# A change to a kernel

A Trainium2 kernel in raw Bass. Each change is traced through the code before it is run; then its result is given, and at the end why.

## The inputs

From the reference program:

~~~python
kernel_name = 'mk_cond_seq_d1_seqx_r2_6d04ed'
~~~

The reference program's inputs, by name, type and shape:

~~~text
x: float32 [16, 512, 512]
cond_1024: float32 [16, 512]
L0_cond_ln1_w: float32 [512]
L0_cond_ln1_b: float32 [512]
L0_cond_ln2_w: float32 [512]
L0_cond_ln2_b: float32 [512]
L0_cond_wq: float32 [512, 512]
L0_cond_bq: float32 [512]
L0_cond_wk: float32 [512, 512]
L0_cond_bk: float32 [512]
L0_cond_wv: float32 [512, 512]
L0_cond_bv: float32 [512]
L0_cond_wo: float32 [512, 512]
L0_cond_bo: float32 [512]
L0_cond_wt_attn: float32 [512, 1024]
L0_cond_bt_attn: float32 [1024]
L0_cond_wt_ffn: float32 [512, 1024]
L0_cond_bt_ffn: float32 [1024]
L0_cond_w1: float32 [512, 2048]
L0_cond_b1: float32 [2048]
L0_cond_w2: float32 [2048, 512]
L0_cond_b2: float32 [512]
~~~

## The kernel

This version passes the check below. Parts that the changes do not touch are left out, as marked.

~~~python
from contextlib import ExitStack
import concourse.bass as bass
from concourse import mybir
ALU = mybir.AluOpType
ACT = mybir.ActivationFunctionType
AX = mybir.AxisListType
F32 = mybir.dt.float32
F32R = mybir.dt.float32r
P = 128
HI, LO = 0, 1
PASSES = [(HI, HI), (HI, LO), (LO, HI)]
Q_LO, Q_HI, K_HI, K_LO = range(4)
STACK_PARTS = [slice(Q_HI, K_HI + 1), slice(Q_LO, K_HI + 1, 2), slice(Q_HI, K_LO + 1, 2)]
EPS = 1e-5
DMA = 16
def r(ap):
    return ap.bitcast(F32R)
def wait(eng, sem, value):
    if isinstance(value, int) and value <= 0:
        return
    eng.wait_ge(sem, value)
def is_batch(b, n):
    return isinstance(b, int) and b == n
def waits(eng, met, *pairs):
    for _, value in pairs:
        if not isinstance(value, int):
            eng.compute_val(value)
    eng.wait_ge(met, 1)
    for sem, value in pairs:
        wait(eng, sem, value)
def conditioned_layer(nc, x, cond, ln1_w, ln1_b, ln2_w, ln2_b, wq, bq, wk, bk, wv, bv, wo, bo,
                      wt_attn, bt_attn, wt_ffn, bt_ffn, w1, b1, w2, b2, attn_out, out):
    NB, T, D = x.shape
    F = w1.shape[1]
    HD = 32
    NH = D // HD
    TT = T // P
    KD = D // P
    KF = F // P
    HG = P // HD
    NG = NH // HG
    RING = 8
    SUB = 4
    VW = 2 * HD + 1
    SCALE = float(HD) ** -0.5
    assert TT == SUB and KD == SUB and NG == SUB and NH == 16 and T == 512 and D == 512
# ... lines 47 to 55 left out
    with ExitStack() as whole:
        def sb(ctx, name, shape):
            return ctx.enter_context(nc.sbuf_tensor(name, shape, F32))
        def sem(name):
            return whole.enter_context(nc.semaphore(name))
        ident = sb(whole, "ident", [P, P])
        vec = sb(whole, "vec", [P, n_vec])
        mod = sb(whole, "mod", [P, 2, 2, KD, NB])
# ... lines 64 to 70 left out
        xt = sb(whole, "xt", [P, T])
        xnT = sb(whole, "xnT", [P, 2, KD, T])
        staging = sb(whole, "staging", [P, 4, T])
        res = [staging]
        bo_b = sb(whole, "bo_b", [P, D])
        ps = [whole.enter_context(nc.psum_tensor(f"ps{i}", [P, 512], F32)) for i in range(8)]
        part1 = ExitStack()
        w_at = {n: sb(part1, f"w_{n}", [P, 2, KD, D]) for n in ("q", "k", "v", "o")}
        scratch = ExitStack()
# ... lines 80 to 87 stand in the diff
        vec_landed, cond_landed = sem("vec_landed"), sem("cond_landed")
        wt_landed = [sem(f"wt_landed{i}") for i in range(2)]
        w_landed = {n: sem(f"w_landed_{n}") for n in w_at}
        ident_zero, ident_done, half_done = sem("ident_zero"), sem("ident_done"), sem("half_done")
        vec_turned, vec_done, cond_turned, condT_done = sem("vec_turned"), sem("vec_done"), sem("cond_turned"), sem("condT_done")
        t_ready, t_copied, mod_ready, mod_step = sem("t_ready"), sem("t_copied"), sem("mod_ready"), sem("mod_step")
        w_hi_done, w_lo_done = sem("w_hi_done"), sem("w_lo_done")
# ... lines 95 to 101 left out
        def moments_and_rows(pool, bb, sems, rows_in, rows_out):
            mv, moments, rs, z = sems
            waits(pool, half_done, (mv, TT * (bb + 1)))
            pool.tensor_scalar(neg_mean[:], mean_var[:, :, 0], -1.0, 0.0, ALU.mult, ALU.add).then_inc(moments, 1)
            pool.tensor_scalar(var_eps[:], mean_var[:, :, 1], EPS, 1.0, ALU.add, ALU.mult).then_inc(moments, 1)
            wait(pool, moments, 2 * (bb + 1))
            pool.tensor_tensor(rstd[:], var_eps[:], minus_half[:], ALU.pow).then_inc(rs, 1)
            waits(pool, half_done, (rs, bb + 1))
            for i in range(TT):
# ... lines 111 to 116 stand in the diff
                sp.dma_start(cond_rows[:], cond).then_inc(cond_landed, DMA)
                for i, w in enumerate((wt_attn, wt_ffn)):
                    sp.dma_start(wt_raw[i][:], w.rearrange("(k p) n -> p k n", p=P)).then_inc(wt_landed[i], DMA)
                    if i == 0:
                        for name, v in VECS:
                            n = v.shape[0] // P
                            sp.dma_start(vec_rows[col[name]:col[name] + n, :],
                                         v.rearrange("(r c) -> r c", c=P)).then_inc(vec_landed, DMA)
                sp.dma_start(xz[:], x_v[0:1].rearrange("o p t d -> (o p) t d")).then_inc(x_landed, DMA)
                for n, w in (("k", wk), ("q", wq), ("v", wv), ("o", wo)):
                    sp.dma_start(w_raw[n][:], w.rearrange("(k p) n -> p k n", p=P)).then_inc(w_landed[n], DMA)
                sp.wait_ge(w_lo_done, 4)
            @block.gpsimd
            def _(pool):
                pool.memset(ident[:], 0.0).then_inc(ident_zero, 1)
                pool.wait_ge(ident_zero, 1)
                pool.affine_select(out=ident[:], in_=ident[:], compare_op=ALU.not_equal, fill=1.0, base=0,
# ... lines 134 to 139 stand in the diff
                pe.wait_ge(cond_landed, DMA)
                for k in range(KD):
                    last = pe.transpose(ps[1][:, k * NB:(k + 1) * NB], cond_rows[:, k * P:(k + 1) * P],
                                        ident[0:NB, 0:NB])
                last.then_inc(cond_turned, 1)
                pe.wait_ge(condT_done, 1)
                for i in range(2):
                    pe.wait_ge(wt_landed[i], DMA)
                    for h in range(2):
                        for k in range(KD):
                            last = pe.matmul(ps[2 + 2 * i + h][0:NB, :], condT[:, k, :], wt_raw[i][:, k, h * D:(h + 1) * D],
                                             start=(k == 0), stop=(k == KD - 1))
                        last.then_inc(t_ready, 1)
                    if i == 0:
                        pe.wait_ge(vec_landed, DMA * len(VECS))
                        pe.transpose(ps[0][:, 0:n_vec], vec_rows[:], ident[0:n_vec, 0:n_vec]).then_inc(vec_turned, 1)
                    pe.wait_ge(t_copied, 2 * (i + 1))
                    for m in range(2 * KD):
                        last = pe.transpose(ps[6 + i][:, m * NB:(m + 1) * NB], t_rows[:, i, m * P:(m + 1) * P],
                                            ident[0:NB, 0:NB])
                    last.then_inc(mod_ready, 1)
            @block.scalar
            def _(act):
                for n in ("k", "q", "v", "o"):
                    act.wait_ge(w_landed[n], DMA)
# ... lines 165 to 174 stand in the diff
                        dve.tensor_copy(t_rows[:, i, h * D:(h + 1) * D], ps[2 + 2 * i + h][0:NB, :]).then_inc(t_copied, 1)
                def modulation(i):
# ... lines 177 to 196 stand in the diff
                dve.wait_ge(vec_turned, 1)
                dve.tensor_copy(vec[:], ps[0][:, 0:n_vec]).then_inc(vec_done, 1)
                dve.wait_ge(vec_done, 1)
                dve.wait_ge(x_landed, DMA)
                for i in range(TT):
                    dve.bn_stats(stats[:, i, :], xz[:, i, :]).then_inc(stats_done, 1)
# ... lines 203 to 217 stand in the diff
        p_lo = sb(part1, "p_lo", [P, 4, T])
        u_sb = sb(part1, "u_sb", [VW, 2, T])
        halves = sb(part1, "halves", [P, 2, 2, T])
        recip_b = sb(part1, "recip_b", [P, T])
        rows = sb(part1, "rows", [P, T])
        sums = sb(part1, "sums", [HG * 16, T // 16])
# ... lines 224 to 230 stand in the diff
        UNITS = [("k", 0, 2, whole_slot(0)), ("q", 0, 2, whole_slot(1)), ("v", 0, 2, whole_slot(2)),
                 ("v", 0, 3, whole_slot(3)), ("k", 0, 3, whole_slot(4)), ("q", 0, 3, whole_slot(5)),
                 ("o", -1, 0, [24, 25, 26]), ("o", -1, 1, [27, 28, 29]), ("o", -1, 2, [30, 31, 32]),
# ... lines 234 to 236 left out
        EVACUATED_AT = {i: subs[-1] + 1 for i, (_, _, _, subs) in enumerate(UNITS)}
        EVACUATED_AT[13] = 53
# ... lines 239 to 245 stand in the diff
                    45: [(1, 0)], 47: [(1, 1)], 48: [(1, 2)], 49: [(1, 3)],
                    57: [(1, 4)], 58: [(1, 5)], 60: [(1, 6)]}
        st_ready, exp_done, split_done, av_done = sem("st_ready"), sem("exp_done"), sem("split_done"), sem("av_done")
        s_ready, max_done = sem("s_ready"), sem("max_done")
        neg_turned, neg_copied = sem("neg_turned"), sem("neg_copied")
        neg_landed = [sem(f"neg_landed{i}") for i in range(2)]
        u_copied, halves_added, normed = sem("u_copied"), sem("halves_added"), sem("normed")
        halves_landed = [sem(f"halves_landed{i}") for i in range(2)]
        sum_landed = [sem(f"sum_landed{i}") for i in range(2)]
        recip_done, recip_row_landed, recip_b_landed = sem("recip_done"), sem("recip_row_landed"), sem("recip_b_landed")
# ... lines 256 to 258 left out
        stack_landed = [sem(f"stack_landed{i}") for i in range(RING)]
# ... lines 260 to 268 left out
        def bank_freed(b, live, i):
            freed = {"k": qk_lo, "q": qk_lo, "v": v_lo, "o": y_copied}
            j, back = i - 2, 0
            while True:
# ... lines 273 to 275 left out
                if isinstance(b, int):
                    if b - back < -1:
                        return freed[kind], 0
                    if not 0 <= b - back + rel < NB:
# ... lines 280 to 282 left out
        def turn_bank_freed(b, i):
            freed = {"neg": neg_copied, "x": xt_copied}
            j, back = i - 1, 0
            while True:
# ... lines 287 to 289 left out
                if isinstance(b, int):
                    if b - back < -1:
                        return freed[kind], 0
                    if not 0 <= b - back + rel < NB:
# ... lines 294 to 296 left out
        def passes(eng, one_pass):
# ... lines 298 to 300 left out
            with eng.Fori(2, NB - 1) as b:
                one_pass(b, {-1, 0, 1})
            one_pass(NB - 1, {-1, 0})
            one_pass(NB, {-1})
        def lagging(tau, lag):
            u = tau - lag
            return (0 if u >= 0 else -1), (u % 64) // SUB, u % SUB
        ones_done = sem("ones_done")
# ... lines 309 to 319 stand in the diff
                    if part == 0:
                        wait(pe, *bank_freed(b, None, i))
                    if kind in "qk":
                        if kind == "k" and n == 0:
                            wait(pe, xn_lo, KD * bb + part + 1)
                        for j, (a, c) in enumerate(PASSES):
                            last = pe.matmul(bank[:], r(w_at[kind][:, a, part, n * P:(n + 1) * P]),
                                             r(xnT[:, c, part, :]), start=(part == 0 and j == 0),
                                             stop=(part == KD - 1 and j == 2))
                        if part == KD - 1:
                            last.then_inc(qk_ready, 1)
                    elif kind == "v":
                        half, tile = n // 2, 2 * (n % 2) + part // 2
                        o = bank[:, (part // 2) * 256:(part // 2) * 256 + 256]
                        for k in (2 * (part % 2), 2 * (part % 2) + 1):
                            for j, (a, c) in enumerate(PASSES):
                                last = pe.matmul(o, r(xnT[:, a, k, tile * P:(tile + 1) * P]),
                                                 r(w_at["v"][:, c, k, half * 256:half * 256 + 256]),
                                                 start=(k == 0 and j == 0), stop=(k == KD - 1 and j == 2))
                        if part == 3:
                            last.then_inc(v_ready, 1)
                    else:
                        for m in range(4 * part, 4 * part + 4):
                            g, j = m // 3, m % 3
                            a, c = PASSES[j]
                            if n == 0 and j == 0:
                                wait(pe, attn_lo, NG * bb + g + 1)
                            last = pe.matmul(bank[:], r(attnT[:, a, g, n * P:(n + 1) * P]),
                                             r(w_at["o"][:, c, g, :]), start=(m == 0), stop=(m == 11))
                        if part == 2:
                            last.then_inc(o_ready, 1)
                def attend(b, live, tau):
                    rel, h, kt = lagging(tau, 3)
                    if rel in live:
# ... lines 354 to 359 left out
                        pe.matmul(U[0:VW, :], r(v_op[:, kt, h, :]), r(p_hi[:, kt, :]),
                                  start=(kt == 0), stop=False)
# ... lines 362 to 367 stand in the diff
                            n = 64 * b + tau
# ... lines 369 to 384 stand in the diff
                            if tau in subs and rel in live:
                                project(b, i, subs.index(tau))
                        for i, (at, kind, rel, n) in enumerate(TURNS):
                            if at != tau or rel not in live:
                                continue
# ... lines 390 to 398 stand in the diff
                                for q in range(TT):
                                    last = pe.transpose(TR[:, q * P:(q + 1) * P], xz[:, q, n * P:(n + 1) * P], ident[:])
                                last.then_inc(x_turned, 1)
                        if s != 2:
                            attend(b, live, tau)
                        if is_batch(b, NB) and tau in FIRST_TURN_AT:
                            f = FIRST_TURN_AT[tau]
                            wait(pe, fz_done, TT)
                            wait(pe, neg_copied, 8 * NB)
                            wait(pe, ft_copied, f)
                            for q in range(TT):
                                last = pe.transpose(TR[:, q * P:(q + 1) * P], xz[:, q, f * P:(f + 1) * P], ident[:])
                            last.then_inc(f_turned, 1)
                passes(pe, one_pass)
            @block.scalar
            def _(act):
                def evacuate(b, i):
                    kind, rel, n, _ = UNITS[i]
                    bank, bb = G[i % 2], b + rel
                    if kind in "qk":
                        wait(act, qk_ready, unit_index(kind, bb, n) + 1)
                        if kind == "k":
                            for j in range(HG):
                                wait(act, stack_landed[(n + 1) % 2 * HG + j], 3 * DMA * (2 * bb + (n + 1) // 2))
                        part, bias = (K_HI, col["bk"]) if kind == "k" else (Q_HI, col["bq"])
                        act.activation(r(staging[:, part, :]), bank[:], ACT.Identity,
                                       bias=vec[:, bias + n:bias + n + 1]).then_inc(qk_hi, 1)
                    elif kind == "v":
# ... lines 427 to 429 left out
                        act.activation(r(v_op[:, k:k + 2, h:h + 8, 0:HD]),
                                       bank[:].rearrange("p (k h e) -> p k h e", k=2, h=8), ACT.Copy).then_inc(v_hi, 1)
                    else:
                        wait(act, o_ready, 4 * bb + n + 1)
                        wait(act, y_stored[n % 2], DMA * (2 * bb + n // 2))
                        act.activation(y_sb[:, n % 2, :], bank[:], ACT.Copy).then_inc(y_copied, 1)
                def one_pass(b, live):
                    for tau in range(64):
                        t, s = tau // SUB, tau % SUB
                        if 0 in live:
                            n = 64 * b + tau
                            wait(act, st_ready, n + 1)
                            wait(act, av_done, n - 3)
                            act.activation(r(p_hi[:, tau % 4, :]), ST[tau % 2][:], ACT.Exp, scale=SCALE)
                        if s == 2:
                            rel, h = (0, t - 1) if t >= 1 else (-1, NH - 1)
                            if rel in live:
                                bb = b + rel
                                wait(act, av_done, 64 * bb + SUB * h + 4)
                                wait(act, halves_landed[h % 2], 2 * DMA * (8 * bb + h // 2))
                                wait(act, sum_landed[h % 2], DMA * (8 * bb + h // 2))
                                act.activation(u_sb[:, h % 2, :], U[0:VW, :], ACT.Copy).then_inc(u_copied, 1)
                        if 0 in live:
                            wait(act, split_done, n - 1)
                            act.activation(p_full[:, tau % 2, :], ST[tau % 2][:], ACT.Exp,
                                           scale=SCALE).then_inc(exp_done, 1)
                        for at, kind, rel, n in TURNS:
                            if kind == "neg" and at + 1 == tau and rel in live:
                                bb = b + rel
# ... lines 459 to 465 stand in the diff
                            wait(act, xn_lo, KD * bb + f)
                            act.activation(xt[:], TR[:], ACT.Identity, bias=mod[:, 0, 1, f, bass.ds(bb, 1)],
                                           scale=mod[:, 0, 0, f, bass.ds(bb, 1)]).then_inc(xt_copied, 1)
                        if is_batch(b, NB) and tau - 1 in FIRST_TURN_AT:
                            f = FIRST_TURN_AT[tau - 1]
                            wait(act, f_turned, f + 1)
                            wait(act, xn_lo, KD * NB)
                            wait(act, fn_lo, f)
                            act.activation(xt[:], TR[:], ACT.Identity, bias=mod[:, 1, 1, f, 0:1],
                                           scale=mod[:, 1, 0, f, 0:1]).then_inc(ft_copied, 1)
# ... lines 476 to 483 stand in the diff
                            act.activation(r(attnT[:, HI, g, :]), halves[:, g % 2, 0, :], ACT.Identity,
                                           bias=vec[:, col["bv"] + g:col["bv"] + g + 1]).then_inc(attn_hi, 1)
# ... lines 486 to 493 stand in the diff
                    if kind in "qk":
                        wait(dve, qk_hi, unit_index(kind, bb, n) + 1)
                        hi, lo, bias = (K_HI, K_LO, col["bk"]) if kind == "k" else (Q_HI, Q_LO, col["bq"])
                        dve.scalar_tensor_tensor(r(staging[:, lo, :]), bank[:], vec[:, bias + n:bias + n + 1],
                                                 staging[:, hi, :], ALU.add, ALU.subtract).then_inc(qk_lo, 1)
                    elif kind == "v":
                        wait(dve, v_hi, 4 * bb + n + 1)
                        k, h = 2 * (n % 2), 8 * (n // 2)
                        dve.tensor_tensor(r(v_op[:, k:k + 2, h:h + 8, HD:2 * HD]),
                                          bank[:].rearrange("p (k h e) -> p k h e", k=2, h=8),
                                          v_op[:, k:k + 2, h:h + 8, 0:HD], ALU.subtract).then_inc(v_lo, 1)
                def first_batch_rows(tau):
                    if tau in FIRST_SUM_AT:
                        i = FIRST_SUM_AT[tau]
                        wait(dve, in_landed[0], 2 * DMA)
                        dve.tensor_tensor(staging[:, i, :], staging[:, i, :], xz[:, i, :], ALU.add).then_inc(summed, 1)
                    if tau in FIRST_BIAS_AT:
# ... lines 511 to 513 left out
                        dve.tensor_tensor(staging[:, i, :], staging[:, i, :], bo_b[:], ALU.add).then_inc(res_done, 1)
                    if tau in FIRST_STATS_AT:
                        i = FIRST_STATS_AT[tau]
                        wait(dve, res_done, i + 1)
                        if i == 0:
                            wait(dve, z_done, TT * NB)
# ... lines 520 to 522 left out
                def one_pass(b, live):
                    for tau in range(64):
# ... lines 525 to 528 left out
                        rel, h = (t + 4) // NH, (t + 4) % NH
                        if rel in live:
                            bb = b + rel
# ... lines 532 to 538 stand in the diff
                            n = 64 * (b + rel) + SUB * h + kt
                            wait(dve, exp_done, n + 1)
                            dve.tensor_tensor(r(p_lo[:, kt, :]), p_full[:, kt % 2, :], p_hi[:, kt, :],
                                              ALU.subtract).then_inc(split_done, 1)
                        if 1 in live and not is_batch(b, -1) and tau in (8, 10, 12, 14):
# ... lines 544 to 547 left out
                        if 1 in live and not is_batch(b, -1) and tau in (9, 11, 13, 15):
                            i = (tau - 9) // 2
                            waits(dve, half_done, (stats_done, TT * (b + 1) + i + 1),
                                  (z_done, TT * (b + 1)))
                            dve.bn_aggr(mean_var[:, i, :], stats[:, i, :]).then_inc(mv_done, 1)
                        if tau - 1 in X_COPY_AT and 1 in live:
# ... lines 554 to 558 left out
                            dve.tensor_copy(r(xnT[:, HI, f, :]), xt[:]).then_inc(xn_hi, 1)
                            wait(dve, xn_hi, KD * bb + f + 1)
                            dve.tensor_tensor(r(xnT[:, LO, f, :]), xt[:], xnT[:, HI, f, :],
                                              ALU.subtract).then_inc(xn_lo, 1)
                        if is_batch(b, NB - 1):
                            first_batch_rows(tau)
                        if is_batch(b, NB) and tau - 2 in FIRST_TURN_AT:
                            f = FIRST_TURN_AT[tau - 2]
                            wait(dve, qk_ready, 2 * KD * NB)
                            wait(dve, v_ready, 4 * NB)
                            wait(dve, ft_copied, f + 1)
                            dve.tensor_copy(r(xnT[:, HI, f, :]), xt[:]).then_inc(fn_hi, 1)
                            wait(dve, fn_hi, f + 1)
                            dve.tensor_tensor(r(xnT[:, LO, f, :]), xt[:], xnT[:, HI, f, :],
                                              ALU.subtract).then_inc(fn_lo, 1)
                        if tau in RECIP_AT and RECIP_AT[tau][0] in live:
                            rel, g = RECIP_AT[tau]
                            bb = b + rel
                            for i in range(2):
# ... lines 578 to 585 stand in the diff
                                                     vec[:, col["bv"] + g:col["bv"] + g + 1], attnT[:, HI, g, :],
                                                     ALU.add, ALU.subtract).then_inc(attn_lo, 1)
# ... lines 588 to 618 stand in the diff
                def one_pass(b, live):
                    for tau in range(64):
                        t, s = tau // SUB, tau % SUB
                        if tau == 0 and 1 in live and not is_batch(b, -1):
                            waits(sp, half_done, (x_turned, KD * (b + 1)))
                            sp.dma_start(xz[:], x_v[bass.ds(b + 1, 1)].rearrange("o p t d -> (o p) t d")
                                         ).then_inc(x_landed, DMA)
                        if is_batch(b, NB - 1) and tau == FIRST_IN_AT:
                            for h in range(NH - HG, NH):
                                sp.wait_ge(stack_landed[h % RING], 3 * DMA * 2 * NB)
                            sp.dma_start(staging[:], x_v[0:1].rearrange("o p t d -> (o p) t d")).then_inc(in_landed[0], DMA)
                            sp.wait_ge(x_turned, KD * NB)
                            for i in range(2):
                                sp.wait_ge(y_stored[i], 2 * DMA)
                            sp.dma_start(xz[:], y_v[0:1].rearrange("o p t d -> (o p) t d")).then_inc(in_landed[0], DMA)
                        for rel, h in STACK_AT.get(tau, ()):
                            if rel not in live:
                                continue
                            bb, g, j = b + rel, h // HG, h % HG
# ... lines 638 to 644 stand in the diff
                            if rel in live:
                                bb, j = b + rel, h % HG
                                waits(sp, half_done, (u_copied, NH * bb + h + 1),
                                      (recip_done, NG * bb + h // HG))
                                sp.dma_start(sums[16 * j:16 * j + 16, :], u_sb[2 * HD:VW, h % 2, :]
                                             ).then_inc(sum_landed[h % 2], DMA)
                                g = h // HG
                                if j == 0:
                                    waits(sp, half_done, (attn_lo, NG * bb + g - 1))
# ... lines 654 to 665 stand in the diff
                                bb = b + rel
                                waits(sp, half_done, (y_copied, 4 * bb + n + 1))
                                sp.dma_start(y_v[bass.ds(bb, 1), :, n, :].rearrange("o p d -> (o p) d"),
                                             y_sb[:, n % 2, :]).then_inc(y_stored[n % 2], DMA)
                sp.dma_start(bo_b[:], bo.rearrange("(a d) -> a d", a=1).partition_broadcast(P)).then_inc(bias_landed, DMA)
                passes(sp, one_pass)
                for i in range(2):
                    sp.wait_ge(y_stored[i], DMA * 2 * NB)
        part1.close()
# ... lines 675 to 677 left out
        hid = sb(part2, "hid", [P, 2, 2, T])
        hid_full = sb(part2, "hid_full", [P, 2, T])
        b2_b = sb(part2, "b2_b", [P, D])
        fnT = [xnT, sb(part2, "fnT_odd", [P, 2, KD, T])]
        res.append(sb(part2, "res_odd", [P, TT, D]))
        ACC, HB, TB = ps[0:4], ps[4:6], ps[6:8]
# ... lines 684 to 686 left out
        for c in range(KF):
            PIECES.append((w1.rearrange("(k p) n -> p k n", p=P)[:, :, c * P:(c + 1) * P],
                           [w1_sb[:, a, :, c * P:(c + 1) * P] for a in (HI, LO)],
                           lambda ap: ap.rearrange("p (k n) -> p k n", k=KD)))
            PIECES.append((w2[c * P:(c + 1) * P, :], [w2_sb[:, a, c, :] for a in (HI, LO)], lambda ap: ap))
# ... lines 692 to 712 left out
        with nc.Block() as block:
            @block.tensor
            def _(pe):
                def one_pass(b, par, live):
                    for c in range(KF):
                        if 0 in live:
                            wait(pe, gelu_done, KF * b + c - 1)
                            for k in range(KD):
# ... lines 721 to 724 left out
                                for j, (a, d) in enumerate(PASSES):
                                    last = pe.matmul(HB[c % 2][:], r(w1_sb[:, a, k, c * P:(c + 1) * P]),
# ... lines 727 to 730 left out
                        if rel in live:
# ... lines 732 to 735 left out
                            for q in range(TT):
                                if cc == 0:
                                    wait(pe, acc_read, TT * bb)
                                for j, (a, d) in enumerate(PASSES):
                                    last = pe.matmul(ACC[q][:], r(hid[:, cc % 2, a, q * P:(q + 1) * P]),
# ... lines 741 to 743 left out
                        for f in turns_at(b, c) if 1 in live else ():
# ... lines 745 to 747 left out
                            for q in range(TT):
                                last = pe.transpose(TB[f % 2][:, q * P:(q + 1) * P], xz[:, q, f * P:(f + 1) * P], ident[:])
# ... lines 750 to 752 left out
            def _(act):
                def split(i):
                    src, dst, shape = PIECES[i]
                    act.wait_ge(fw_landed[i % TT], DMA * (i // TT + 1))
                    act.activation(r(dst[HI]), shape(raw[i % TT]), ACT.Copy).then_inc(fw_hi, 1)
# ... lines 758 to 777 left out
            def _(dve):
                def split(i):
                    src, dst, shape = PIECES[i]
                    dve.wait_ge(fw_hi, i + 1)
                    dve.tensor_tensor(r(dst[LO]), shape(raw[i % TT]), dst[HI], ALU.subtract).then_inc(fw_lo, 1)
# ... lines 783 to 885 left out
~~~

## The check

Each version is built for the chip and then run in the instruction-level simulator with its race detector on. The run must end, and the outputs must be finite and agree with the reference within bounds. A version can fail by a data race, a semaphore race, a deadlock, NaN or inf, wrong values, a read of memory that it has not written, or a refusal by the build. The simulator fills memory that was never written with NaN and refuses most reads of bytes that still belong to an earlier tile.

## Change 1, to the kernel above

~~~diff
--- before.py
+++ after.py
@@ -80,8 +80,8 @@
         vec_rows = sb(scratch, "vec_rows", [n_vec, P])
         cond_rows = sb(scratch, "cond_rows", [NB, D])
         condT = sb(scratch, "condT", [P, KD, NB])
-        one_plus = sb(scratch, "one_plus", [P, NB])
-        shift_part = sb(scratch, "shift_part", [P, NB])
+        one_plus = sb(scratch, "one_plus", [P, 2, KD, NB])
+        shift_part = sb(scratch, "shift_part", [P, 2, KD, NB])
         t_rows = sb(scratch, "t_rows", [NB, 2, 2 * D])
         wt_raw = [sb(scratch, f"wt_raw{i}", [P, KD, 2 * D]) for i in range(2)]
         w_raw = {n: sb(scratch, f"w_raw_{n}", [P, KD, D]) for n in w_at}
@@ -111,6 +111,10 @@
                 pool.tensor_scalar(rows_out[:, i, :], rows_in[:, i, :], neg_mean[:, i:i + 1], rstd[:, i:i + 1],
                                    ALU.add, ALU.mult).then_inc(z, 1)
         ATTN_NORM, FFN_NORM = (mv_done, moments_done, rstd_done, z_done), (fmv_done, fmoments_done, frstd_done, fz_done)
+        def split_weight(eng, i):
+            n = ("k", "q", "v", "o")[i]
+            eng.wait_ge(w_hi_done, i + 1)
+            eng.tensor_tensor(r(w_at[n][:, LO]), w_raw[n][:], w_at[n][:, HI], ALU.subtract).then_inc(w_lo_done, 1)
         with nc.Block() as block:
             @block.sync
             def _(sp):
@@ -134,6 +138,7 @@
                                    pattern=[[-1, P]], channel_multiplier=1).then_inc(ident_done, 1)
                 pool.memset(minus_half[:], -0.5).then_inc(half_done, 1)
                 moments_and_rows(pool, 0, ATTN_NORM, xz, xz)
+                split_weight(pool, 2)
             @block.tensor
             def _(pe):
                 pe.wait_ge(ident_done, 1)
@@ -165,10 +170,6 @@
                     act.activation(r(w_at[n][:, HI]), w_raw[n][:], ACT.Copy).then_inc(w_hi_done, 1)
             @block.vector
             def _(dve):
-                def split(i):
-                    n = ("k", "q", "v", "o")[i]
-                    dve.wait_ge(w_hi_done, i + 1)
-                    dve.tensor_tensor(r(w_at[n][:, LO]), w_raw[n][:], w_at[n][:, HI], ALU.subtract).then_inc(w_lo_done, 1)
                 def copy_t(i):
                     for h in range(2):
                         dve.wait_ge(t_ready, 2 * i + h + 1)
@@ -177,20 +178,21 @@
                     w_c, b_c, t_c = [[col[n] for n in names] for names in (("ln1_w", "ln1_b", "bt_attn"),
                                                                           ("ln2_w", "ln2_b", "bt_ffn"))][i]
                     dve.wait_ge(mod_ready, i + 1)
+                    step = (3 * KD + 1) * i
                     for f in range(KD):
-                        step = 4 * (KD * i + f)
-                        shift_ps = ps[6 + i][:, f * NB:(f + 1) * NB]
                         scale_ps = ps[6 + i][:, (KD + f) * NB:(KD + f + 1) * NB]
-                        dve.tensor_scalar(one_plus[:], scale_ps, vec[:, t_c + KD + f:t_c + KD + f + 1], 1.0,
+                        dve.tensor_scalar(one_plus[:, i, f, :], scale_ps, vec[:, t_c + KD + f:t_c + KD + f + 1], 1.0,
                                           ALU.add, ALU.add).then_inc(mod_step, 1)
-                        dve.wait_ge(mod_step, step + 1)
-                        dve.tensor_scalar(mod[:, i, 0, f, :], one_plus[:], vec[:, w_c + f:w_c + f + 1], None,
+                    for f in range(KD):
+                        dve.wait_ge(mod_step, step + f + 1)
+                        dve.tensor_scalar(mod[:, i, 0, f, :], one_plus[:, i, f, :], vec[:, w_c + f:w_c + f + 1], None,
                                           ALU.mult).then_inc(mod_step, 1)
-                        dve.tensor_scalar(shift_part[:], one_plus[:], vec[:, b_c + f:b_c + f + 1],
+                        dve.tensor_scalar(shift_part[:, i, f, :], one_plus[:, i, f, :], vec[:, b_c + f:b_c + f + 1],
                                           vec[:, t_c + f:t_c + f + 1], ALU.mult, ALU.add).then_inc(mod_step, 1)
-                        dve.wait_ge(mod_step, step + 3)
-                        dve.tensor_tensor(mod[:, i, 1, f, :], shift_part[:], shift_ps, ALU.add).then_inc(mod_step, 1)
-                        dve.wait_ge(mod_step, step + 4)
+                    dve.wait_ge(mod_step, step + 3 * KD)
+                    dve.tensor_tensor(mod[:, i, 1].rearrange("p f b -> p (f b)"), shift_part[:, i].rearrange("p f b -> p (f b)"),
+                                      ps[6 + i][:, 0:KD * NB], ALU.add).then_inc(mod_step, 1)
+                    dve.wait_ge(mod_step, step + 3 * KD + 1)
                 dve.wait_ge(cond_turned, 1)
                 dve.tensor_copy(condT[:].rearrange("p k b -> p (k b)"), ps[1][:, 0:KD * NB]).then_inc(condT_done, 1)
                 copy_t(0)
@@ -203,15 +205,14 @@
                 for i in range(TT):
                     dve.wait_ge(stats_done, i + 1)
                     dve.bn_aggr(mean_var[:, i, :], stats[:, i, :]).then_inc(mv_done, 1)
+                split_weight(dve, 0)
+                split_weight(dve, 1)
                 copy_t(1)
                 modulation(0)
-                split(0)
-                split(1)
                 modulation(1)
-                split(2)
-                split(3)
+                split_weight(dve, 3)
         scratch.close()
-        stack = sb(part1, "stack", [P, RING, 2, T])
+        stack = sb(part1, "stack", [P, 2, RING, T])
         v_op = sb(part1, "v_op", [P, TT, NH, VW])
         p_full = sb(part1, "p_full", [P, 2, T])
         p_hi = sb(part1, "p_hi", [P, 4, T])
@@ -224,7 +225,7 @@
         recips = sb(part1, "recips", [HG * 16, T // 16])
         attnT = sb(part1, "attnT", [P, 2, NG, T])
         y_sb = sb(part1, "y_sb", [P, 2, D])
-        neg_max = sb(part1, "neg_max", [P, 2, TT, 2])
+        neg_max = sb(part1, "neg_max", [P, 2, 2, TT])
         ST, S, G, TR, U = ps[0:2], ps[2:4], ps[4:6], ps[6], ps[7]
         def whole_slot(t):
             return [SUB * t + s for s in range(SUB)]
@@ -239,7 +240,7 @@
         TURNS = sorted([(SUB * t + 1, "neg", (t + 2) // NH, (t + 2) % NH // 2) for t in range(0, NH, 2)]
                        + [(27, "x", 1, 0), (29, "x", 1, 1), (31, "x", 1, 2), (35, "x", 1, 3)])
         X_COPY_AT = {28: 0, 30: 1, 32: 2, 36: 3}
-        ATTN_AT = {37: (0, 0), 49: (0, 1), 1: (-1, 2), 17: (-1, 3)}
+        ATTN_AT = {37: (0, 0), 49: (0, 1), 3: (-1, 2), 17: (-1, 3)}
         RECIP_AT = {23: (0, 0), 39: (0, 1), 55: (0, 2), 7: (-1, 3)}
         STACK_AT = {0: [(0, 7)], 10: [(0, 8)], 11: [(0, 9)], 13: [(0, 10)], 16: [(0, 11)],
                     26: [(0, 12)], 27: [(0, 13)], 29: [(0, 14)], 32: [(0, 15)],
@@ -309,11 +310,35 @@
         FIRST_IN_AT = 36
         FIRST_SUM_AT, FIRST_BIAS_AT = {44: 0, 45: 1, 46: 2, 47: 3}, {48: 0, 49: 1, 50: 2, 51: 3}
         FIRST_STATS_AT = {52: 0, 53: 1, 54: 2, 55: 3}
-        FIRST_TURN_AT = {3: 0, 5: 1, 7: 2, 9: 3}
+        FIRST_TURN_AT = {3: 0, 6: 1, 8: 2, 10: 3}
+        ATTN_AT_LAST, LAST_GROUP_AT = {12: (-1, 2), 17: (-1, 3)}, 14
+        def attn_at(b, tau):
+            return (ATTN_AT_LAST if is_batch(b, NB) else ATTN_AT).get(tau)
+        last_row_landed, last_b_landed = sem("last_row_landed"), sem("last_b_landed")
+        def recip_to_rows(eng, bb, g, last=False):
+            waits(eng, half_done, (recip_done, NG * bb + g + 1),
+                  (recip_b_landed, HG * DMA * (NG * bb + g)))
+            row_landed, b_landed = (last_row_landed, last_b_landed) if last else (recip_row_landed, recip_b_landed)
+            eng.dma_start(rows[32:32 + HG, :], recips[:]).then_inc(row_landed, DMA)
+            waits(eng, half_done, (row_landed, DMA if last else DMA * (NG * bb + g + 1)),
+                  (normed, NG * bb + g))
+            for j in range(HG):
+                eng.dma_start(recip_b[HD * j:HD * (j + 1), :],
+                              rows[32 + j:33 + j, :].unsqueeze(1).broadcast_to([1, HD, T])).then_inc(b_landed, DMA)
+        def normalise(eng, bb, g, last=False):
+            for i in range(2):
+                wait(eng, halves_landed[i], 2 * DMA * (8 * bb + 2 * g + 2))
+            a = halves[:, g % 2, 0, :]
+            eng.tensor_tensor(a, a, halves[:, g % 2, 1, :], ALU.add).then_inc(halves_added, 1)
+            wait(eng, halves_added, NG * bb + g + 1)
+            if last:
+                wait(eng, last_b_landed, HG * DMA)
+            else:
+                wait(eng, recip_b_landed, HG * DMA * (NG * bb + g + 1))
+            eng.tensor_tensor(a, a, recip_b[:], ALU.mult).then_inc(normed, 1)
         with nc.Block() as block:
             @block.tensor
             def _(pe):
-                pe.wait_ge(ones_done, 2)
                 def project(b, i, part):
                     kind, rel, n, subs = UNITS[i]
                     bank, bb = G[i % 2], b + rel
@@ -362,6 +387,8 @@
                         pe.matmul(U[0:VW, :], r(v_op[:, kt, h, :]), r(p_lo[:, kt, :]),
                                   start=False, stop=(kt == TT - 1)).then_inc(av_done, 1)
                 def one_pass(b, live):
+                    if is_batch(b, 0):
+                        pe.wait_ge(ones_done, 2)
                     for tau in range(64):
                         t, s = tau // SUB, tau % SUB
                         if 0 in live:
@@ -369,16 +396,16 @@
                             wait(pe, exp_done, n - 1)
                             if s == 0 and t % 2 == 0:
                                 wait(pe, neg_landed[t // 2 % 2], DMA * (4 * b + t // 4 + 1))
-                            pe.matmul(ST[tau % 2][:], r(stack[0:97, t % RING, 1, s * P:(s + 1) * P]),
-                                      r(stack[0:97, t % RING, 0, :]), start=True, stop=True).then_inc(st_ready, 1)
+                            pe.matmul(ST[tau % 2][:], r(stack[0:97, 1, t % RING, s * P:(s + 1) * P]),
+                                      r(stack[0:97, 0, t % RING, :]), start=True, stop=True).then_inc(st_ready, 1)
                         rel, h = (t + 4) // NH, (t + 4) % NH
                         if rel in live:
                             m = 64 * (b + rel) + SUB * h + s
                             wait(pe, max_done, m - 1)
                             if s == 0:
                                 wait(pe, stack_landed[h % RING], 3 * DMA * (2 * (b + rel) + h // RING + 1))
-                            pe.matmul(S[tau % 2][:], r(stack[0:96, h % RING, 0, s * P:(s + 1) * P]),
-                                      r(stack[0:96, h % RING, 1, :]), start=True, stop=True).then_inc(s_ready, 1)
+                            pe.matmul(S[tau % 2][:], r(stack[0:96, 0, h % RING, s * P:(s + 1) * P]),
+                                      r(stack[0:96, 1, h % RING, :]), start=True, stop=True).then_inc(s_ready, 1)
                         if s == 2:
                             attend(b, live, tau)
                         for i, (_, rel, _, subs) in enumerate(UNITS):
@@ -390,9 +417,8 @@
                             if kind == "neg":
                                 wait(pe, max_done, 64 * (b + rel) + 8 * n + 8)
                                 wait(pe, *turn_bank_freed(b, i))
-                                for q in range(TT):
-                                    last = pe.transpose(TR[0:2, q * P:(q + 1) * P], neg_max[:, n % 2, q, :], ident[:])
-                                last.then_inc(neg_turned, 1)
+                                pe.transpose(TR[0:2 * TT, 0:P], neg_max[:, n % 2].rearrange("p h q -> p (h q)"),
+                                             ident[:]).then_inc(neg_turned, 1)
                             else:
                                 wait(pe, z_done, TT * (b + rel + 1))
                                 wait(pe, *turn_bank_freed(b, i))
@@ -459,7 +485,7 @@
                                 wait(act, neg_turned, 8 * bb + n + 1)
                                 wait(act, neg_landed[n % 2], DMA * (4 * bb + n // 2))
                                 p0 = 64 * (n % 2)
-                                act.activation(r(rows[p0:p0 + 2, :]), TR[0:2, :], ACT.Copy).then_inc(neg_copied, 1)
+                                act.activation(r(rows[p0:p0 + 2 * TT, 0:P]), TR[0:2 * TT, 0:P], ACT.Copy).then_inc(neg_copied, 1)
                         if tau in X_COPY_AT and 1 in live:
                             f, bb = X_COPY_AT[tau], b + 1
                             wait(act, x_turned, KD * bb + f + 1)
@@ -476,8 +502,8 @@
                         for i, (_, rel, _, _) in enumerate(UNITS):
                             if EVACUATED_AT[i] == tau and rel in live:
                                 evacuate(b, i)
-                        if tau in ATTN_AT and ATTN_AT[tau][0] in live:
-                            rel, g = ATTN_AT[tau]
+                        if attn_at(b, tau) and attn_at(b, tau)[0] in live:
+                            rel, g = attn_at(b, tau)
                             bb = b + rel
                             wait(act, normed, NG * bb + g + 1)
                             wait(act, o_ready, 4 * bb)
@@ -486,8 +512,6 @@
                 passes(act, one_pass)
             @block.vector
             def _(dve):
-                dve.memset(v_op[:, :, :, 2 * HD:VW], 1.0).then_inc(ones_done, 1)
-                dve.memset(stack[96:97, :, 1, :], 1.0).then_inc(ones_done, 1)
                 def evacuate(b, i):
                     kind, rel, n, _ = UNITS[i]
                     bank, bb = G[i % 2], b + rel
@@ -532,7 +556,7 @@
                             wait(dve, s_ready, 64 * bb + SUB * h + s + 1)
                             if s == 0 and h % 2 == 0:
                                 wait(dve, neg_turned, 8 * bb + h // 2 - 1)
-                            dve.tensor_reduce(neg_max[:, h // 2 % 2, s, h % 2:h % 2 + 1], S[tau % 2][:], AX.X,
+                            dve.tensor_reduce(neg_max[:, h // 2 % 2, h % 2, s:s + 1], S[tau % 2][:], AX.X,
                                               ALU.max, negate=True).then_inc(max_done, 1)
                         rel, h, kt = lagging(tau, 1)
                         if rel in live:
@@ -578,8 +602,10 @@
                                 wait(dve, sum_landed[i], DMA * (8 * bb + 2 * g + 2))
                             wait(dve, recip_row_landed, DMA * (NG * bb + g))
                             dve.reciprocal(recips[:], sums[:]).then_inc(recip_done, 1)
-                        if tau - 1 in ATTN_AT and ATTN_AT[tau - 1][0] in live:
-                            rel, g = ATTN_AT[tau - 1]
+                        if is_batch(b, NB) and tau == LAST_GROUP_AT:
+                            normalise(dve, NB - 1, NG - 1, last=True)
+                        if attn_at(b, tau - 1) and attn_at(b, tau - 1)[0] in live:
+                            rel, g = attn_at(b, tau - 1)
                             bb = b + rel
                             wait(dve, attn_hi, NG * bb + g + 1)
                             dve.scalar_tensor_tensor(r(attnT[:, LO, g, :]), halves[:, g % 2, 0, :],
@@ -588,31 +614,22 @@
                 passes(dve, one_pass)
             @block.gpsimd
             def _(pool):
-                def normalise(bb, g):
-                    waits(pool, half_done, (recip_done, NG * bb + g + 1))
-                    pool.dma_start(rows[32:32 + HG, :], recips[:]).then_inc(recip_row_landed, DMA)
-                    waits(pool, half_done, (recip_row_landed, DMA * (NG * bb + g + 1)))
-                    for j in range(HG):
-                        pool.dma_start(recip_b[HD * j:HD * (j + 1), :],
-                                       rows[32 + j:33 + j, :].unsqueeze(1).broadcast_to([1, HD, T])
-                                       ).then_inc(recip_b_landed, DMA)
-                    for i in range(2):
-                        wait(pool, halves_landed[i], 2 * DMA * (8 * bb + 2 * g + 2))
-                    a = halves[:, g % 2, 0, :]
-                    pool.tensor_tensor(a, a, halves[:, g % 2, 1, :], ALU.add).then_inc(halves_added, 1)
-                    wait(pool, halves_added, NG * bb + g + 1)
-                    wait(pool, recip_b_landed, HG * DMA * (NG * bb + g + 1))
-                    pool.tensor_tensor(a, a, recip_b[:], ALU.mult).then_inc(normed, 1)
+                pool.memset(stack[96:97, 1, :, :], 1.0).then_inc(ones_done, 1)
+                pool.wait_ge(ones_done, 1)
+                pool.memset(v_op[:, :, :, 2 * HD:VW], 1.0).then_inc(ones_done, 1)
+                pool.wait_ge(ones_done, 2)
                 def one_pass(b, live):
-                    if -1 in live:
-                        normalise(b - 1, 3)
+                    if -1 in live and not is_batch(b, NB):
+                        recip_to_rows(pool, b - 1, 3)
+                        normalise(pool, b - 1, 3)
                     if 1 in live and not is_batch(b, -1):
                         moments_and_rows(pool, b + 1, ATTN_NORM, xz, xz)
                     if 0 in live:
                         for g in range(3):
                             if g == 2 and is_batch(b, NB - 1):
                                 moments_and_rows(pool, 0, FFN_NORM, staging, xz)
-                            normalise(b, g)
+                            recip_to_rows(pool, b, g)
+                            normalise(pool, b, g)
                 passes(pool, one_pass)
             @block.sync
             def _(sp):
@@ -638,7 +655,7 @@
                             waits(sp, half_done, (qk_lo, 2 * KD * bb + 2 * g + 2),
                                   (st_ready, 64 * bb + SUB * (h - RING) + 4))
                             for i, parts in enumerate(STACK_PARTS):
-                                sp.dma_start(stack[HD * i:HD * (i + 1), h % RING, :, :],
+                                sp.dma_start(stack[HD * i:HD * (i + 1), :, h % RING, :],
                                              staging[HD * j:HD * (j + 1), parts, :]).then_inc(stack_landed[h % RING], DMA)
                         if s == 0:
                             rel, h = (0, t - 2) if t >= 2 else (-1, t + NH - 2)
@@ -654,12 +671,14 @@
                                 for c in range(2):
                                     sp.dma_start(halves[HD * j:HD * (j + 1), g % 2, c, :],
                                                  u_sb[HD * c:HD * (c + 1), h % 2, :]).then_inc(halves_landed[h % 2], DMA)
+                        if is_batch(b, NB) and tau == LAST_GROUP_AT:
+                            recip_to_rows(sp, NB - 1, NG - 1, last=True)
                         for at, kind, rel, n in TURNS:
                             if kind == "neg" and at + 2 == tau and rel in live:
                                 bb, p0 = b + rel, 64 * (n % 2)
                                 wait(sp, neg_copied, 8 * bb + n + 1)
                                 h = 2 * n % RING
-                                sp.dma_start(stack[96:97, h:h + 2, 0, :], rows[p0:p0 + 2, :]
+                                sp.dma_start(stack[96:97, 0, h:h + 2, :].rearrange("a h t -> a (h t)"), rows[p0:p0 + 2 * TT, 0:P]
                                              ).then_inc(neg_landed[n % 2], DMA)
                         for i, (kind, rel, n, _) in enumerate(UNITS):
                             if kind == "o" and EVACUATED_AT[i] + 1 == tau and rel in live:
~~~

### Trace

1. Hunks in order.
 - `one_plus`, `shift_part` grow to `[P, 2, KD, NB]`.
 - `split_weight(eng, i)` replaces the DVE `split`. Pool takes index 2 (v); DVE takes 0 and 1 earlier and 3 last.
 - `modulation` is batched, with new `mod_step` counts and one wide add from `ps[6 + i]`.
 - `stack` becomes `[P, 2, RING, T]` and `neg_max` becomes `[P, 2, 2, TT]`.
 - `ATTN_AT` key 1 becomes 3. `FIRST_TURN_AT`, `ATTN_AT_LAST` and `LAST_GROUP_AT` are changed or new.
 - `recip_to_rows` and `normalise` take an engine. `last_row_landed` and `last_b_landed` are added.
 - The ones memsets move to Pool; PE's `ones_done` wait moves to pass 0.
 - The neg transpose, its copy into `rows` and its DMA to `stack` row 96 change shape.
 - In pass NB at tau 14, SP and DVE handle group 3 instead of Pool.

2. Weight split. ACT increments `w_hi_done` in order k, q, v, o. Pool waits for 3, so `w_at["v"]` HI is written, and `w_raw["v"]` landed before ACT read it. `w_lo_done` has two incrementing engines; can its wait be met early? The sole printed wait is `sp.wait_ge(w_lo_done, 4)`, and exactly four increments exist, so all are needed. All operands are SBUF, which Pool may access. DVE's `split_weight(dve, 3)` is its last work, so the count also covers modulation before `scratch.close()`. Pool's memset of `stack` over old scratch bytes comes in the next Block, after the last readers.

3. Start-up blocking. DVE now waits on ACT's k and q before `copy_t(1)`. ACT waits only on weight DMAs, which SP issues without waiting on DVE. PE waits on `t_copied` 2, then 4; `copy_t(0)` is still early. Pool's split follows its moments, whose `mv_done` DVE posts before its splits. No cycle.

4. `modulation` with KD = 4. For i=0 `step` is 0: the first loop posts 1..4, and the second waits 1, 2, 3, 4 for its own `one_plus[f]`, posting 5..12. The wait at 12 covers every `shift_part`; the add posts 13 and the last wait is 13. For i=1 `step` = 13, matching. DVE is strict FIFO, so counts name particular instructions. Shift occupies columns `f*NB` for f 0..3, so `ps[6+i][:, 0:KD*NB]` has the flattened `(f b)` order. One input is PSUM and one SBUF, as the Trainium skill on PSUM allows for VectorE.

5. Stack layout. The DMA destination `stack[32i.., :, h%8, :]` is `[32,2,512]`, matching `staging[..., parts, :]`. Part 0 is Q, part 1 is K. ST uses index 1 as stationary and 0 as moving; S does the reverse, as before. The ones row is `stack[96:97, 1, :, :]` (K side), the neg row `stack[96:97, 0, ...]`. These agree and are disjoint.

6. Neg path. DVE writes `neg_max[:, slot, h%2, s]`; PE waits for `8*n + 8` maxima, so all eight columns are written. One transpose of `[128,8]` gives `TR[0:8, 0:128]`, row `4*head + q`. ACT copies to `rows[p0:p0+8, 0:P]`, p0 = 0 or 64; recip rows 32..35 stay clear. The DMA reads 8×128 and writes `stack[96:97, 0, h:h+2, :]` flattened to 1024: head, then q, then position, which is the query order. h is 0, 2, 4 or 6, so the slice stays inside RING. Does a source of `[8,128]` fit a destination `[1,1024]`? The kept copy `sums[16*j:16*j+16, :]` from a `[1,512]` row has the same kind of unequal shapes with equal element counts. The partition is in dim 0 on both sides.

7. Ones. Could PE read them before they exist? Pass -1 has only rel 1 live: S reads `stack[0:96]`, while ST and `attend` need rel 0 or -1. Pass 0 opens with `pe.wait_ge(ones_done, 2)`, and Pool posts both memsets before its passes. ACT and DVE write `v_op` columns 0..63, the memset column 64. The opening calls of `passes` are left out; the rule for b and live points to an integer pass 0.

8. `ATTN_AT` in a middle pass. ACT takes (-1,2) at tau 3, DVE at 4. SP's reuse of halves slot 0 comes at t=2 (tau 8), waiting for `attn_lo` 4bb-1, which DVE's tau 4 supplies. Pool's group 2 depends on heads up to 11 of the earlier pass, so ACT's wait on `normed` closes no circle.

9. `recip_to_rows` on Pool. For group g the wait `recip_b_landed` 64·(4bb+g) frees `rows[32:36]` from earlier broadcasts, and `normed` 4bb+g frees `recip_b`. Both counts are earlier Pool groups, so they arrive.

10. Last pass, SP. Pool posted 4NB-1 groups. SP at tau 14 waits `recip_done` 4NB (DVE tau 7), `recip_b_landed` 64·(4NB-1) and `normed` 4NB-1: all exact totals. DVE's tau 7 needs `sum_landed` from SP tau 0 and 4, and `recip_row_landed` 16·(4NB-1), which Pool has posted. The row wait is 16 and the broadcast total 64 on fresh semaphores, matching `HG * DMA`.

11. Can mixed increments on `halves_added` or `normed` satisfy the wrong wait? DVE's own `halves_added` wait is for 4NB. Before tau 14 DVE ran tau 13, waiting `attn_hi` 4NB-1; ACT's tau 12 had waited `normed` 4NB-1, posted after Pool's last `halves_added`. So Pool's increments precede DVE's. DVE's `normed` increment needs `last_b_landed`, hence SP's wait has already passed. ACT tau 17 then waits 4NB. Halves for heads 14 and 15 come from SP tau 0 and 4, before tau 14.

12. First turns. PE 3, 6, 8, 10; ACT 4, 7, 9, 11; DVE 5, 8, 10, 12. ACT 7 needs `fn_lo` 1 from DVE 5; PE 8 needs `ft_copied` 2 from ACT 7; ACT 11 needs `fn_lo` 3 from DVE 10. DVE is finished at 12, before its wait at 14. The chain advances.

13. Weighing: no fault follows from the printed lines. The riskiest new access is DVE's `normalise` of the last group, sharing `halves_added` and `normed` with Pool; the `attn_hi` wait at tau 13 behind ACT's `normed` wait closes it. Residual doubt lies in the build's view of Pool's float32r write and the omitted pass calls. The forecast is that the version passes.

Verdict before the run: it passes the check (chance of passing: 86 in 100).

### Result

The version passed the check.

## Why change 1 passed

A near version failed with a data race:

~~~text
RaceCondition: Single-core race (core 0)
WRITE(rows) without proper synchronization with prior op READ(rows) that updates recip_b_landed to 3984, but this WRITE only waited on recip_b_landed >= 3968. Both are SDMA packets (numbered per (queue, engine) ring, over the whole run, in the order their producers registered them): prior is packets on SWDGE queue 0 (qPoolDynamic) engines 0,1,2,3,4,5,6,7,8,9,10,11,12,13,14,15 (#311 on engine 0); current is packets on HWDGE queue of SP (qSPDynamicHW) engines 0,1,2,3 (#1760 on engine 0): different DMA queues, and nothing but a waited semaphore orders packets across queues. Remedy: wait the earli [cut]
[cut]
~~~

From that version to this one (the hunks that bear on the fault; 2 others are left out):

~~~diff
--- before.py
+++ after.py
@@ -315,13 +315,16 @@
         def attn_at(b, tau):
             return (ATTN_AT_LAST if is_batch(b, NB) else ATTN_AT).get(tau)
-        def recip_to_rows(eng, bb, g):
-            waits(eng, half_done, (recip_done, NG * bb + g + 1))
-            eng.dma_start(rows[32:32 + HG, :], recips[:]).then_inc(recip_row_landed, DMA)
-            waits(eng, half_done, (recip_row_landed, DMA * (NG * bb + g + 1)),
+        last_row_landed, last_b_landed = sem("last_row_landed"), sem("last_b_landed")
+        def recip_to_rows(eng, bb, g, last=False):
+            waits(eng, half_done, (recip_done, NG * bb + g + 1),
+                  (recip_b_landed, HG * DMA * (NG * bb + g)))
+            row_landed, b_landed = (last_row_landed, last_b_landed) if last else (recip_row_landed, recip_b_landed)
+            eng.dma_start(rows[32:32 + HG, :], recips[:]).then_inc(row_landed, DMA)
+            waits(eng, half_done, (row_landed, DMA if last else DMA * (NG * bb + g + 1)),
                   (normed, NG * bb + g))
             for j in range(HG):
                 eng.dma_start(recip_b[HD * j:HD * (j + 1), :],
-                              rows[32 + j:33 + j, :].unsqueeze(1).broadcast_to([1, HD, T])).then_inc(recip_b_landed, DMA)
-        def normalise(eng, bb, g):
+                              rows[32 + j:33 + j, :].unsqueeze(1).broadcast_to([1, HD, T])).then_inc(b_landed, DMA)
+        def normalise(eng, bb, g, last=False):
             for i in range(2):
                 wait(eng, halves_landed[i], 2 * DMA * (8 * bb + 2 * g + 2))
@@ -667,5 +673,5 @@
                                                  u_sb[HD * c:HD * (c + 1), h % 2, :]).then_inc(halves_landed[h % 2], DMA)
                         if is_batch(b, NB) and tau == LAST_GROUP_AT:
-                            recip_to_rows(sp, NB - 1, NG - 1)
+                            recip_to_rows(sp, NB - 1, NG - 1, last=True)
                         for at, kind, rel, n in TURNS:
                             if kind == "neg" and at + 2 == tau and rel in live:
~~~

The fragile place is the last group, where SP takes over the `rows[32:32 + HG, :]` write while Pool's broadcasts for the group before may still be reading those rows on another DMA queue. The line that keeps it right is the first wait in `recip_to_rows`: `(recip_b_landed, HG * DMA * (NG * bb + g))`. For the last group it demands 64·(4NB-1), the full total of every earlier broadcast.

In the near version `recip_to_rows` itself waited only on `recip_done` before that write. Its message names the `rows` write on SP's queue against a Pool-queue read that brings `recip_b_landed` to 3984, while only 3968 had been waited for. 3968 is 62·64, and 3984 is one 16 more: the first broadcast of the 63rd group. With 64 groups (NB = 16, inferred from these counts), that is the group just before the last, and the new wait asks for 63·64 = 4032. The message states the rule: only a waited semaphore orders packets across queues. The Trainium skill on DMA agrees that completion semaphores are the ordering available.

The same edit gives SP's transfers `last_row_landed` and `last_b_landed`, so SP and Pool do not increment one DMA semaphore; no run shown isolates that part.

The trace in hindsight. The forecast was right. Step 10 decided it: it found the `recip_b_landed` wait at 64·(4NB-1) as an exact total ahead of SP's write; step 9 named what that wait frees, `rows[32:36]`. Step 11's ordering of `halves_added` and `normed` recounts correctly through ACT's tau 12 and DVE's tau 13. Step 13 ranked the shared compute counters as riskiest, whereas the near failure lay in the `rows` handover of step 10. Step 7 rested on the left-out calls of `passes`, and step 6 on comparison with the kept `sums` DMA for unequal shapes; the result settles both for the check, along with step 13's doubt about Pool's float32r write. Behaviour on a chip: not run.

To carry over. When one group of a buffer's DMA work moves to another issuing engine, check that the new writer waits for the full completion count of the old queue's last reads of that buffer, not just for its own data.
